# A change to a kernel

A Trainium2 kernel in raw Bass. Each change is traced through the code before it is run; then its result is given, and at the end why.

## The inputs

From the reference program:

~~~python
kernel_name = 'mk_perceiver_d2_seqx_r2_0c2e60'
~~~

The reference program's inputs, by name, type and shape:

~~~text
x: float32 [4, 128, 512]
ctx_1024: float32 [4, 2048, 512]
L0_xattn_Wq: float32 [512, 512]
L0_xattn_bq: float32 [512]
L0_xattn_Wk: float32 [512, 512]
L0_xattn_bk: float32 [512]
L0_xattn_Wv: float32 [512, 512]
L0_xattn_bv: float32 [512]
L0_xattn_Wo: float32 [512, 512]
L0_xattn_bo: float32 [512]
L0_attn_W_in: float32 [2320, 512]
L0_attn_conv_w: float32 [1280, 4]
L0_attn_conv_b: float32 [1280]
L0_attn_dt_bias: float32 [16]
L0_attn_A_log: float32 [16]
L0_attn_D_param: float32 [16]
L0_attn_norm_w: float32 [1024]
L0_attn_W_out: float32 [512, 1024]
L0_ffn_gate_w: float32 [8, 512]
L0_ffn_gate_b: float32 [8]
L0_ffn_expert_bias: float32 [8]
L0_ffn_w1: float32 [8, 512, 2048]
L0_ffn_b1: float32 [8, 2048]
L0_ffn_w2: float32 [8, 2048, 512]
L0_ffn_b2: float32 [8, 512]
L1_xattn_w_q: float32 [512, 512]
L1_xattn_b_q: float32 [512]
L1_xattn_w_kv: float32 [512, 1024]
L1_xattn_b_kv: float32 [1024]
L1_xattn_w_out: float32 [512, 512]
L1_xattn_b_out: float32 [512]
L1_attn_Wq: float32 [512, 512]
L1_attn_bq: float32 [512]
L1_attn_Wk: float32 [512, 512]
L1_attn_bk: float32 [512]
L1_attn_Wv: float32 [512, 512]
L1_attn_bv: float32 [512]
L1_attn_Wo: float32 [512, 512]
L1_attn_bo: float32 [512]
L1_ffn_gate_w: float32 [8, 512]
L1_ffn_w_gate: float32 [8, 256, 512]
L1_ffn_w_up: float32 [8, 256, 512]
L1_ffn_w_down: float32 [8, 512, 256]
~~~

## The kernel

This version passes the check below. Parts that the changes do not touch are left out, as marked.

~~~python
from contextlib import ExitStack
import math
import concourse.bass as bass
from concourse import mybir
F32 = mybir.dt.float32
ALU = mybir.AluOpType
ACT = mybir.ActivationFunctionType
AX = mybir.AxisListType
P = 128
B = 4
T = B * P
D = 512
KD = D // P
# ... lines 14 to 17 left out
H = 16
DK = D // H
G = H // 4
DI = 1024
NS = 128
HD = 64
CB = (DI + 2 * NS) // P
TAPS = 4
# ... lines 26 to 31 stand in the diff
EPS = 1e-5
# ... lines 33 to 39 stand in the diff
NCOL = _n
ROW = {}
_n = 0
for _name, _w in (("bo0", D), ("bv1", D), ("bo1", D), ("bv2", D), ("bo2", D),
# ... lines 44 to 48 left out
class Tiles:
    def __init__(self, sems, plan, banks=8):
        self.ready, self.read = sems[0], {"act": sems[1], "dve": sems[2]}
        self.banks = banks
        self.number, self.reader, self.count = {}, {}, {}
# ... lines 54 to 60 left out
    def bank(self, key):
        return self.number[key] % self.banks
    def wait_free(self, pe, key):
        n = self.number[key] - self.banks
        if n >= 0:
            old = self.keys[n]
            pe.wait_ge(self.read[self.reader[old]], self.count[old])
    def wait_ready(self, eng, key):
        eng.wait_ge(self.ready, self.number[key] + 1)
    def wait_read(self, eng, key):
        eng.wait_ge(self.read[self.reader[key]], self.count[key])
    def signal(self, key):
        return self.read[self.reader[key]]
def build(nc, a, out):
    ctx = ExitStack()
    with ctx:
        def sb(name, shape):
            return ctx.enter_context(nc.sbuf_tensor(name, shape, F32))
        def sem(name):
            return ctx.enter_context(nc.semaphore(name))
        F32R = mybir.dt.float32r
        def overlay(name, at, shape, dt=F32):
            size = 4 * math.prod(shape[1:])
            assert at + size <= OVERLAY, name
            return nc.alloc_sbuf_tensor_at(name, shape, dt, offset=overlay_at + at)
        X = sb("X", [P, B, D])
        xn = sb("xn", [P, B, D])
        cols = sb("cols", [P, NCOL])
        bv0 = sb("bv0", [P, D])
        heads_of = sb("heads_of", [P, 4])
        ident = sb("ident", [P, P])
        ones8 = sb("ones8", [E, P])
        ramp8 = sb("ramp8", [P, E])
# ... lines 94 to 98 left out
        onehot = sb("onehot", [P, B, E])
# ... lines 100 to 106 left out
        KB = 1024
# ... lines 108 to 126 left out
        arena = overlay("arena", 0, [P, ARENA])
        xnT = overlay("xnT", 136 * KB, [P, KD, T])
        rows = overlay("rows", 144 * KB, [P, NROW])
        choiceT = overlay("choiceT", 165 * KB, [E, T])
        choiceE = overlay("choiceE", 167 * KB, [E, 2, T])
        dts = overlay("dts", 171 * KB, [P, 10, B * H])
# ... lines 133 to 138 stand in the diff
            v = arena[0:dt_p, at * 512:at * 512 + n]
            if len(shape) == 2:
                v = v.rearrange("p (a b) -> p a b", a=shape[0])
            if len(shape) == 3:
                v = v.rearrange("p (a b c) -> p a b c", a=shape[0], b=shape[1])
            return v
# ... lines 145 to 156 left out
        GT = part(35, B, P)
        gated = part(48, B, DI)
        gT = part(38, DI // P, T)
# ... lines 160 to 188 stand in the diff
        def row(name):
            return rows[:, ROW[name][0]:ROW[name][1]]
        consts_made = sem("consts_made")
# ... lines 192 to 200 left out
        s2 = [sem("s2_ready"), sem("s2_act"), sem("s2_dve")]
# ... lines 202 to 207 left out
        masks_made = sem("masks_made")
# ... lines 209 to 238 left out
        gated_ready = sem("gated_ready")
        sq_ready = sem("sq_ready")
        dtx_ready = sem("dtx_ready")
        w1_loaded = [sem(f"w1_loaded{n}") for n in range(NW)]
# ... lines 243 to 256 stand in the diff
        sm_probs = sem("sm_probs")
        csum_ready = sem("csum_ready")
        attn_ready = [sem("attn_readyA"), sem("attn_readyB"), sem("attn_readyC")]
# ... lines 260 to 262 left out
        choiceT_ready = sem("choiceT_ready")
        choice_row = sem("choice_row")
        spread = sem("spread")
# ... lines 266 to 271 stand in the diff
        sp_waited = sem("sp_waited")
        def turn_plan(st):
            return [((st, "turn", b), "act") for b in range(B)]
        plan1 = turn_plan("n0") + [(("q0", m), "dve") for m in range(G)]
        tiles1 = Tiles(s1, plan1)
        plan2 = turn_plan("a0") + [(("o0", b), "dve") for b in range(B)] + turn_plan("n1")
# ... lines 278 to 281 left out
        plan2 += [(("gt", b), "dve") for b in range(B)]
        SEG = [(b, q) for b in range(B) for q in range(4)]
        for n, (b, q) in enumerate(SEG):
            plan2 += [(("seg", b, q), "act")]
            if n % 4 == 3:
                plan2 += [(("y", b, 0), "dve"), (("y", b, 1), "dve")]
# ... lines 288 to 294 stand in the diff
            p += [(("k" + st, m), "act") for m in range(G)] + [(("v" + st, b), "dve") for b in range(B)]
            if st == "3":
                p += [("row0", "act")]
# ... lines 298 to 307 left out
        tiles3 = Tiles(s3, plan3)
# ... lines 309 to 320 left out
        def _(sp):
            def wait_in_loop(semaphore, value):
                sp.wait_ge(semaphore, value)
                sp.sem_inc(sp_waited, 1)
            sp.dma_start(X[:], a["x"].rearrange("b p d -> p b d")).then_inc(x_loaded, 16)
            sp.dma_start(cols[:], a["cols"]).then_inc(consts_loaded, 16)
            sp.dma_start(bv0[:], a["bv0"]).then_inc(consts_loaded, 16)
            sp.dma_start(wq0[:], a["wq0"]).then_inc(w0_loaded, 16)
            sp.dma_start(w_raw[:], a["w_kv0"]).then_inc(w_loaded, 16)
            for j in range(NZB):
                sp.dma_start(ctx_raw[:, j], a["ctxT"][0, j]).then_inc(ctx_loaded[j], 16)
            with sp.Fori(0, B - 1) as b:
                for j in range(NZB):
                    wait_in_loop(kv_tile, b * 2 * H + (PROLOGUE + tiles_before(8 + j) + 1))
                    sp.dma_start(ctx_raw[:, j], a["ctxT"][bass.ds(b + 1, 1), j].rearrange("o p k z -> (o p) k z"))\
                      .then_inc(ctx_loaded[j], 16)
            sp.wait_ge(kv_tile, PROLOGUE + 2 * H * B - 12)
            sp.dma_start(wo0, a["wo0"]).then_inc(wo0_loaded, 16)
            for dst, src in ((w_xbc, "w_xbc"), (w_zdt, "w_zdt"), (w_out, "w_out")):
# ... lines 340 to 370 stand in the diff
        def _(pool):
            def near_diagonal(m, start, keep, fill, pattern, channel, made, count):
                pool.memset(m, start).then_inc(made, 1)
                pool.wait_ge(made, count)
                pool.affine_select(out=m, in_=m, compare_op=keep, fill=fill, base=0, pattern=pattern,
                                   channel_multiplier=channel).then_inc(made, 1)
# ... lines 377 to 391 left out
            def split_queries(n, q):
                mask = heads_of[:].unsqueeze(2).to_broadcast([P, 4, P])
                pool.sem_inc(pool_step, 1)
                pool.tensor_tensor(q_hi[:], q, mask, ALU.mult).then_inc(q_hi_made, 1)
                pool.wait_ge(q_hi_made, n + 1)
                pool.sem_inc(pool_step, 1)
                pool.tensor_tensor(q_lo[:], q, q_hi[:].bitcast(F32), ALU.subtract).then_inc(q_rest_made, 1)
                pool.wait_ge(q_rest_made, n + 1)
                pool.tensor_tensor(q_lo[:], q_lo[:].bitcast(F32), mask, ALU.mult).then_inc(q_ready, 1)
# ... lines 401 to 420 left out
            with pool.Fori(0, B - 1) as b:
                batch_splits(b, False)
            batch_splits(B - 1, True)
            pool.wait_ge(o_written, B * G + 2)
# ... lines 425 to 430 stand in the diff
        @block.scalar
        def _(act):
            steps = [0]
            def step(ins):
                steps[0] += 1
                ins.then_inc(act_step, 1)
                act.wait_ge(act_step, steps[0])
# ... lines 438 to 441 left out
            def turn_read(tiles, st, dst):
                for b in range(B):
                    tiles.wait_ready(act, (st, "turn", b))
                    act.activation(dst[:, :, b * P:(b + 1) * P],
                                   ps[:, tiles.bank((st, "turn", b))].rearrange("p (k t) -> p k t", k=KD),
                                   ACT.Copy).then_inc(tiles.read["act"], 1)
            rstd_start(0)
            act.wait_ge(w_loaded, 16)
            for n in range(2):
                act.activation(w_hi[:, n], w_raw[:, n], ACT.Copy).then_inc(w_hi_made, 1)
# ... lines 452 to 457 left out
            def exps(s, i):
                act.wait_ge(max_ready, s + 1)
                act.wait_ge(turned, 4 * s + 4)
                for c in range(2):
                    act.activation(probs[:, c * 1024:(c + 1) * 1024],
                                   ps[:, 2 * c:2 * c + 2].rearrange("p a z -> p (a z)"), ACT.Exp,
                                   bias=negmax[:, i % 2, 0:1], accum_out=rsum[:, (i // 4) % 2, i % 4, c:c + 1])\
# ... lines 465 to 512 left out
            for n, (b, f) in enumerate([(b, f) for b in range(B) for f in range(2)]):
# ... lines 514 to 516 left out
                act.activation(sig[:, n % 4], ps[:, tiles2.bank(("z", b, f))], ACT.Sigmoid).then_inc(z_sig, 1)
# ... lines 518 to 524 left out
            for b in range(B):
                for f in range(2):
                    tiles2.wait_ready(act, ("xt", b, f))
                    act.activation(xtok[:, b, f * 512:(f + 1) * 512], ps[:, tiles2.bank(("xt", b, f))],
                                   ACT.Copy).then_inc(tiles2.read["act"], 1)
            for n, (b, q) in enumerate(SEG):
# ... lines 531 to 533 left out
                act.activation(decay[:, n % 4], ps[:, tiles2.bank(("seg", b, q))], ACT.Exp)\
                   .then_inc(tiles2.read["act"], 1)
            for b in range(B):
                act.wait_ge(gated_ready, b + 1)
                step(act.activation(sqj, gated[:, b], ACT.Square, accum_out=small[:, 4, b:b + 1]))
            act.sem_inc(sq_ready, 1)
# ... lines 540 to 542 left out
            for b in range(B):
                for f in range(2):
                    tiles2.wait_ready(act, ("gturn", b, f))
                    act.activation(gT[:, 4 * f:4 * f + 4, b * P:(b + 1) * P],
                                   ps[:, tiles2.bank(("gturn", b, f))].rearrange("p (k t) -> p k t", k=4),
                                   ACT.Copy).then_inc(tiles2.read["act"], 1)
            rstd_start(2)
# ... lines 550 to 563 stand in the diff
                for m in range(G):
                    tiles3.wait_ready(act, ("k" + st, m))
                    act.activation(kT[:, m], ps[:, tiles3.bank(("k" + st, m))], ACT.Identity,
                                   bias=col(kbias, m)).then_inc(tiles3.read["act"], 1)
                if st == "3":
# ... lines 569 to 572 left out
                    ins.then_inc(tiles3.read["act"], 1)
                for b in range(B):
                    for g in range(G):
                        n = b * G + g
                        base = 0 if st == "3" else B * G
                        act.wait_ge(sm_scaled, base + n + 1)
                        if n >= 1 or st == "4":
                            act.wait_ge(sm_probs, base + n)
                        act.activation(pr[:, n % 4], sc[:, n % 4], ACT.Exp).then_inc(sm_exp, 1)
# ... lines 582 to 584 left out
                        act.activation(prT[:, n % 4], ps[:, tiles3.bank(("t" + st, b, g))], ACT.Copy)\
                           .then_inc(tiles3.read["act"], 1)
# ... lines 587 to 608 left out
        def _(dve):
            steps = [0]
            def step(ins):
                steps[0] += 1
                ins.then_inc(dve_step, 1)
                dve.wait_ge(dve_step, steps[0])
# ... lines 615 to 668 left out
            def context_sum(batch, n):
                j, k = n // 2, slice(n % 2 * 2, n % 2 * 2 + 2)
                dve.wait_ge(ctx_loaded[j], batch * 16 + 16)
                dst = csum_blk[:, j, k] if isinstance(batch, int) else \
# ... lines 673 to 686 left out
            def group_output(n, g, batch):
                def own(ins, k):
# ... lines 689 to 694 left out
                dst = xn[:, batch, g * P:(g + 1) * P] if isinstance(batch, int) else \
                    xn[:, bass.ds(batch, 1), g * P:(g + 1) * P].rearrange("p o t -> p (o t)")
                dve.tensor_tensor(dst.rearrange("p (h d) -> p h d", h=4),
                                  ps[:, 6, g % 2 * P:(g % 2 + 1) * P].rearrange("p (h d) -> p h d", h=4),
                                  osum[:, 2].unsqueeze(2).to_broadcast([P, 4, DK]), ALU.mult).then_inc(o_written, 1)
# ... lines 700 to 724 left out
            with dve.Fori(0, B - 1) as b:
                for i in range(1, H + 1):
                    head(b * H + i, i, b * 2 * H + (PROLOGUE + tiles_before(i)), b)
            for i in range(1, H + 1):
# ... lines 729 to 735 stand in the diff
                tiles2.wait_ready(dve, ("dt", b))
                dve.tensor_tensor(dts[:, 0, b * H:(b + 1) * H], ps[:, tiles2.bank(("dt", b)), 0:H],
                                  row("dt_bias"), ALU.add).then_inc(tiles2.read["dve"], 1)
            tiles2.wait_read(dve, ("dt", B - 1))
            step(dve.tensor_scalar(dts[:, 8], dts[:, 0], -1.0, None, ALU.mult))
            dve.tensor_tensor(dts[:, 1], dts[:, 0], dts[:, 8], ALU.max).then_inc(dt_in, 1)
            dve.wait_ge(dt_step_act, 1)
            dve.tensor_scalar(dts[:, 3], dts[:, 2], 1.0, None, ALU.add).then_inc(dt_in, 1)
# ... lines 744 to 757 left out
            for n, (b, f) in enumerate([(b, f) for b in range(B) for f in range(2)]):
                dve.wait_ge(z_sig, n + 1)
                dve.tensor_tensor(zsil[:, b, f * 512:(f + 1) * 512], ps[:, tiles2.bank(("z", b, f))],
                                  sig[:, n % 4], ALU.mult).then_inc(tiles2.read["dve"], 1)
            preb = pre.rearrange("p m (b t) -> p m b t", b=B)
            def silu(m):
                dve.wait_ge(conv_sig, m + 1)
                dve.tensor_tensor(conv[:, m], conv[:, m], sig[:, m % 4], ALU.mult).then_inc(conv_ready, 1)
# ... lines 766 to 769 left out
                step(dve.tensor_scalar(cm, preb[:, m, :, 0:P], col("conv_w", m * TAPS), None, ALU.mult))
                for k in range(1, TAPS):
                    step(dve.scalar_tensor_tensor(cm, preb[:, m, :, k:k + P], col("conv_w", m * TAPS + k), cm,
                                                  ALU.mult, ALU.add))
                dve.tensor_scalar(cm, cm, col("conv_b", m), None, ALU.add).then_inc(conv_acc, 1)
# ... lines 775 to 820 left out
            dve.tensor_scalar(small[:, 5], small[:, 4], 1.0 / DI, EPS, ALU.mult, ALU.add).then_inc(dt_in, 1)
            dve.wait_ge(sq_ready, 2)
            newton(small[:, 5], small[:, 6], small[:, 7])
            for b in range(B):
                dve.scalar_tensor_tensor(gated[:, b], gated[:, b], small[:, 6, b:b + 1], row("norm_w"),
                                         ALU.mult, ALU.mult).then_inc(gated_ready, 1)
            add_output(tiles2, "mo")
            layernorm(2)
            def gating(tiles, st, bias):
                for b in range(B):
                    tiles.wait_ready(dve, (st, b))
                    o = slice(b * E, (b + 1) * E)
                    src = ps[:, tiles.bank((st, b)), 0:E]
# ... lines 834 to 837 left out
                    ins.then_inc(tiles.read["dve"], 1)
# ... lines 839 to 847 left out
                step(dve.tensor_tensor(view(2), view(0), topv[:, 0].unsqueeze(2).to_broadcast([P, B, E]),
                                       ALU.is_equal))
                step(dve.tensor_tensor(view(3), view(2), ramp8[:].unsqueeze(1).to_broadcast([P, B, E]), ALU.mult))
                step(dve.tensor_reduce(topv[:, 2], view(3), AX.X, ALU.max))
                step(dve.tensor_tensor(view(1), view(3), topv[:, 2].unsqueeze(2).to_broadcast([P, B, E]),
# ... lines 853 to 875 stand in the diff
                    tiles3.wait_ready(dve, ("q" + st, m))
                    dve.tensor_scalar(qT[:, m], ps[:, tiles3.bank(("q" + st, m))], col(qbias, m),
                                      1.0 if st == "3" else QSCALE, ALU.add, ALU.mult)\
                       .then_inc(tiles3.read["dve"], 1)
                for b in range(B):
                    tiles3.wait_ready(dve, ("v" + st, b))
                    dve.tensor_tensor(vt[:, b], ps[:, tiles3.bank(("v" + st, b))], row(vbias), ALU.add)\
                       .then_inc(tiles3.read["dve"], 1)
                if st == "4":
# ... lines 885 to 887 left out
                    dve.memset(v0[0:1], 0.0).then_inc(o_ready, 1)
                S4 = lambda v: v.rearrange("p (h z) -> p h z", h=4)
                base = 0 if st == "3" else B * G
                for b in range(B):
                    for g in range(G):
                        n = b * G + g
                        tiles3.wait_ready(dve, ("s" + st, b, g))
                        src = ps[:, tiles3.bank(("s" + st, b, g))]
                        s4, mx = sc[:, n % 4], negmax[:, n % 2]
                        if st == "3":
                            step(dve.tensor_tensor(S4(s4), S4(src), causal[:], ALU.add))
                            step(dve.tensor_reduce(mx, S4(s4), AX.X, ALU.max))
                            dve.tensor_tensor(S4(s4), S4(s4), mx.unsqueeze(2).to_broadcast([P, 4, P]),
                                              ALU.subtract).then_inc(sm_scaled, 1)
                        else:
                            step(dve.tensor_reduce(mx, S4(src), AX.X, ALU.max))
                            dve.tensor_tensor(S4(s4), S4(src), mx.unsqueeze(2).to_broadcast([P, 4, P]),
                                              ALU.subtract).then_inc(sm_scaled, 1)
                        dve.wait_ge(sm_scaled, base + n + 1)
                        dve.sem_inc(tiles3.read["dve"], 1)
# ... lines 908 to 916 left out
                    src = ps[:, tiles3.bank(("pv" + st, b))]
# ... lines 918 to 951 left out
            with dve.Fori(0, E // 2) as i:
                for n in range(2):
# ... lines 954 to 960 left out
                    for m in range(IB):
                        dve.wait_ge(g_sig, i * 4 + n * 2 + m + 1)
                        dve.tensor_tensor(huF[n][:, m], ps[:, m], sgF[n][:, m], ALU.mult).then_inc(hu_step, 1)
                        dve.wait_ge(hu_step, i * 4 + n * 2 + m + 1)
                        dve.wait_ge(gu_tile, i * 8 + n * 4 + m * 2 + 2)
                        dve.tensor_tensor(huF[n][:, m], huF[n][:, m], ps[:, 2], ALU.mult).then_inc(hu_ready, 1)
            dve.wait_ge(expert_done, E + 2)
            for b in range(B):
                dve.tensor_copy(X[:, b], ps[:, 4 + b]).then_inc(y_added, 1)
        @block.tensor
        def _(pe):
            def turn(tiles, st, src, wait):
                for b in range(B):
# ... lines 974 to 978 left out
                    ins.then_inc(tiles.ready, 1)
            def by_channel(tiles, key, w, m, xT, width=P):
# ... lines 981 to 984 left out
                ins.then_inc(tiles.ready, 1)
            def by_token(tiles, key, xT, b, w, lo, hi, chunks=KD):
# ... lines 987 to 990 left out
                ins.then_inc(tiles.ready, 1)
            pe.sem_inc(kv_read, 1)
            pe.sem_inc(probs_ready, 2)
            pe.sem_inc(turned, 4)
            pe.sem_inc(probsT_read["act"], 1)
# ... lines 996 to 1003 stand in the diff
            pe.wait_ge(consts_made, 9)
            turn(tiles1, "n0", xn, lambda b: pe.wait_ge(xn_ready[0], b + 1))
            tiles1.wait_read(pe, ("n0", "turn", B - 1))
# ... lines 1007 to 1049 left out
            def values(s, i, n, q):
# ... lines 1051 to 1054 left out
                at, d = g % 2 * P + r * DK, g % 2 * P + r * DK
# ... lines 1056 to 1060 left out
            def head(s, i, n, tile, before=True, scores=True, project=True, more_values=True):
                vt, pair = value_tiles(i)
                vt = vt if more_values else []
# ... lines 1064 to 1096 left out
            for i in range(1, H + 1):
                head((B - 1) * H + i, i, (B - 1) * G, (B - 1) * 2 * H + PROLOGUE + tiles_before(i), scores=i < H,
                     project=i < H - G, more_values=i < 8)
# ... lines 1100 to 1128 left out
            for n, (b, q) in enumerate(SEG):
# ... lines 1130 to 1135 left out
                ins.then_inc(tiles2.ready, 1)
                if n % 4 == 3:
                    pe.wait_ge(dtx_ready, b + 1)
                    for f in range(2):
# ... lines 1140 to 1146 left out
                        ins.then_inc(tiles2.ready, 1)
            for b in range(B):
                pe.wait_ge(gated_ready, B + b + 1)
                for f in range(2):
# ... lines 1151 to 1155 left out
                    ins.then_inc(tiles2.ready, 1)
            for b in range(B):
                tiles2.wait_read(pe, ("gturn", b, 1))
                by_token(tiles2, ("mo", b), gT, b, w_out, 0, D, chunks=DI // P)
            turn(tiles2, "n2", xn, lambda b: pe.wait_ge(xn_ready[2], b + 1))
            tiles2.wait_read(pe, ("n2", "turn", B - 1))
            g0 = cols[:, COL["gate0"][0]:COL["gate0"][1]].rearrange("p (k e) -> p k e", k=KD)
# ... lines 1163 to 1200 stand in the diff
                    by_channel(tiles3, ("k" + st, m), wk, m, kvT)
                for b in range(B):
                    by_token(tiles3, ("v" + st, b), kvT, b, wv, 0, D)
                if st == "3":
# ... lines 1205 to 1210 left out
                    ins.then_inc(tiles3.ready, 1)
# ... lines 1212 to 1216 left out
                base = 0 if st == "3" else B * G
                for b in range(B):
                    for r in range(4):
# ... lines 1220 to 1226 left out
                        ins.then_inc(tiles3.ready, 1)
                        key = ("t" + st, b, r)
                        pe.wait_ge(sm_exp, base + n + 1)
# ... lines 1230 to 1285 left out
def _cols(v):
    return v.reshape(-1, 128).T
# ... lines 1288 to 1290 left out
def kernel(**inputs):
# ... lines 1292 to 1300 left out
    arrays = {
        "x": v["x"],
        "ctxT": ctx.reshape(B, NZB, ZB, KD, P).transpose(0, 1, 4, 3, 2),
        "ctx_head": ctx[:, :P].reshape(B, P, KD, P).transpose(3, 2, 0, 1).reshape(P, KD, T),
        "wq0": _chunks(v["L0_xattn_Wq"].T),
        "w_kv0": np.stack([_chunks(v[n].T) for n in ("L0_xattn_Wk", "L0_xattn_Wv")], axis=1),
        "bv0": np.broadcast_to(v["L0_xattn_bv"], (P, D)),
        "wo0": _chunks(v["L0_xattn_Wo"].T),
# ... lines 1309 to 1315 stand in the diff
        "woA": _chunks(v["L1_xattn_w_out"]),
        "wqB": _chunks(v["L1_attn_Wq"].T), "wkB": _chunks(v["L1_attn_Wk"].T),
        "wvB": _chunks(v["L1_attn_Wv"].T), "woB": _chunks(v["L1_attn_Wo"].T),
        "wg": v["L1_ffn_w_gate"].transpose(0, 2, 1).reshape(E, KD, P, I1).transpose(0, 2, 1, 3),
        "wu": v["L1_ffn_w_up"].transpose(0, 2, 1).reshape(E, KD, P, I1).transpose(0, 2, 1, 3),
        "wd": v["L1_ffn_w_down"].transpose(0, 2, 1).reshape(E, IB, P, D).transpose(0, 2, 1, 3),
    }
    conv_w = v["L0_attn_conv_w"].reshape(CB, P, TAPS).transpose(1, 0, 2).reshape(P, CB * TAPS)
    gates = [v[n].T.reshape(KD, P, E).transpose(1, 0, 2).reshape(P, KD * E) for n in ("L0_ffn_gate_w", "L1_ffn_gate_w")]
# ... lines 1325 to 1331 stand in the diff
        v["L0_ffn_gate_b"], v["L0_ffn_expert_bias"]])[None], (P, NROW))
    arrays = {f"in_{n}": np.ascontiguousarray(x) for n, x in arrays.items()}
    assert arrays["in_cols"].shape == (P, NCOL)
# ... lines 1335 to 1341 left out
~~~

## The check

Each version is built for the chip and then run in the instruction-level simulator with its race detector on. The run must end, and the outputs must be finite and agree with the reference within bounds. A version can fail by a data race, a semaphore race, a deadlock, NaN or inf, wrong values, a read of memory that it has not written, or a refusal by the build. The simulator fills memory that was never written with NaN and refuses most reads of bytes that still belong to an earlier tile. The race detector takes semaphore waits and drains, with what follows from them, as order. Queue order serves between TensorE's matmuls and transposes, except in the row-tile case below; on another engine it does not order a compute instruction's write after an earlier compute instruction's read, whatever the distance. It also counts as data races, when nothing orders them, two engines on one PSUM bank and 32-partition quadrant, reads included; two matmuls from different row tiles of one tiling mode into one bank and quadrant; and two Pool instructions in which different Q7 cores both read or both write the same 16 partitions, the cores being counted from each operand's start partition. A wait on an engine's compute instruction covers its earlier compute instructions. Most reads of SBUF or PSUM bytes last written under another tensor's name are refused, padding included.

## Change 1, to the kernel above

~~~diff
--- before.py
+++ after.py
@@ -26,6 +26,8 @@
 E = 8
 FF = 2048
 FQ = FF // 4
+MORE = (T - 1) // P
+TILES = E + MORE
 I1 = 256
 IB = I1 // P
 MASK = 1.0e12
@@ -33,7 +35,7 @@
 COL = {}
 _n = 0
 for _name, _w in (("bq0", 4), ("bk0", 4), ("bq1", 4), ("bk1", 4), ("bv1x", 4), ("bq2", 4), ("bk2", 4),
-                  ("conv_w", CB * TAPS), ("conv_b", CB), ("b1", E * FF // P),
+                  ("conv_w", CB * TAPS), ("conv_b", CB),
                   ("gate0", KD * E), ("gate1", KD * E)):
     COL[_name] = (_n, _n + _w)
     _n += _w
@@ -133,6 +135,14 @@
         causal = overlay("causal", 174 * KB, [P, 4, P])
         upper = overlay("upper", 176 * KB, [P, P])
         later = overlay("later", 177 * KB, [P, P])
+        count = overlay("count", 178 * KB, [P, P])
+        ones = overlay("ones", 178 * KB + 512, [P, P])
+        own = overlay("own", 179 * KB, [P, 8])
+        route = overlay("route", 180 * KB, [P, 8, 2 * E])
+        rank = overlay("rank", 181 * KB, [P, 2, B, E])
+        slot = overlay("slot", 182 * KB, [P, B])
+        expert = overlay("expert", 182 * KB + 64, [P, 4])
+        expert_int = overlay("expert_int", 182 * KB + 96, [P, 4], mybir.dt.int32)
         def part(at, *shape, dt_p=P):
             n = math.prod(shape)
             assert at * 512 + n <= ARENA, (at, shape)
@@ -160,29 +170,33 @@
         xtok = part(60, B, DI)
         sqj = part(36, DI)
         NW = 4
-        w1q = [part(4 * n, KD, FQ) for n in range(NW)]
-        w2q = [part(4 * (NW + n), 4, D) for n in range(NW)]
-        hT = [part(8 * NW + 4 * n, 4, T) for n in range(2)]
-        b2 = part(8 * NW + 8, D, dt_p=E)
-        onehotT = part(8 * NW + 9, T, dt_p=E)
-        onecol = part(8 * NW + 10, B)
-        wqA, wkA, wvA, woA = (part(4 * n, KD, D) for n in range(4))
-        wqB, wkB, wvB, woB = (part(16 + 4 * n, KD, D) for n in range(4))
-        ctx_head = part(32, KD, T)
-        qT = part(36, G, T)
-        kT = part(40, G, T)
-        vt = part(44, B, D)
-        v0 = part(48, B, D)
-        sc = part(52, 4, 4 * P)
+        w1q = [overlay(f"w1q{n}", 4 * n * (KD * FQ + 8), [P, KD * FQ + 4])[:] for n in range(NW)]
+        w2q = [part(at, 4, D) for at in (27, 31, 56, 60)]
+        hT = [part(36 + n, 4, P) for n in range(2)]
+        xg = part(38, KD, P)
+        pick = part(39, B, P)
+        put = part(40, T)
+        y_tile = part(41, D)
+        slot_row = part(42, T)
+        slot_diag = part(43, B, P)
+        b2 = part(44, D, dt_p=E)
+        onehotT = part(45, T, dt_p=E)
+        wqA, wkA, wvA, woA, ctx_head = (part(at, KD, D) for at in (17, 21, 48, 52, 64))
+        wqB, wkB, wvB, woB = (part(4 * n, KD, D) for n in range(4))
+        qT = part(25, G, T)
+        kT = part(29, G, T)
+        vt = part(33, B, D)
+        v0 = part(37, B, D)
+        sc = part(41, 4, 4 * P)
         pr = part(56, 4, 4 * P)
         prT = part(60, 4, 4 * P)
         o1 = part(64, B, D)
-        wg = [part(6 * n, KD, I1) for n in range(2)]
-        wu = [part(6 * n + 2, KD, I1) for n in range(2)]
-        wd = [part(6 * n + 4, IB, D) for n in range(2)]
-        xsT = [part(16 + 4 * n, KD, T) for n in range(2)]
-        sgF = [part(24 + 2 * n, IB, T) for n in range(2)]
-        huF = [part(28 + 2 * n, IB, T) for n in range(2)]
+        wg = [part(at, KD, I1) for at in (17, 48)]
+        wu = [part(at, KD, I1) for at in (19, 50)]
+        wd = [part(at, IB, D) for at in (21, 52)]
+        xsT = [part(25 + 4 * n, KD, T) for n in range(2)]
+        sgF = [part(33 + 2 * n, IB, T) for n in range(2)]
+        huF = [part(37 + 2 * n, IB, T) for n in range(2)]
         ps = ctx.enter_context(nc.psum_tensor("ps", [P, 8, 512], F32))
         def col(name, i=0):
             return cols[:, COL[name][0] + i:COL[name][0] + i + 1]
@@ -243,14 +257,21 @@
         w2_loaded = [sem(f"w2_loaded{n}") for n in range(NW)]
         b2_loaded = sem("b2_loaded")
         onehot_ready = sem("onehot_ready")
-        col_copied = sem("col_copied")
-        b2_product = sem("b2_product")
-        hu_step = sem("hu_step")
-        h_tile = sem("h_tile")
+        experts_known = sem("experts_known")
+        diag_ready = sem("diag_ready")
+        pick_ready = sem("pick_ready")
+        put_ready = sem("put_ready")
+        tile_step = sem("tile_step")
+        gathered = sem("gathered")
+        xg_ready = sem("xg_ready")
+        h_quarter = sem("h_quarter")
         h_written = sem("h_written")
         quarter_done = sem("quarter_done")
+        y_written = sem("y_written")
+        combined = sem("combined")
         y_added = sem("y_added")
-        wDE_loaded = sem("wDE_loaded")
+        wD_loaded = sem("wD_loaded")
+        wE_loaded = sem("wE_loaded")
         o_ready = sem("o_ready")
         sm_scaled = sem("sm_scaled")
         sm_exp = sem("sm_exp")
@@ -266,6 +287,7 @@
         xs_ready = sem("xs_ready")
         gu_tile = sem("gu_tile")
         g_sig = sem("g_sig")
+        hu_step = sem("hu_step")
         hu_ready = sem("hu_ready")
         expert_done = sem("expert_done")
         stored = sem("stored")
@@ -288,7 +310,7 @@
         plan2 += [(("gturn", b, f), "act") for b in range(B) for f in range(2)]
         plan2 += [(("mo", b), "dve") for b in range(B)]
         plan2 += turn_plan("n2") + [(("gate0", b), "dve") for b in range(B)]
-        plan2 += [("oneT", "act")]
+        plan2 += [("rank", "dve"), ("oneT", "act"), ("slot_row", "dve")]
         tiles2 = Tiles(s2, plan2)
         def small_plan(st):
             p = turn_plan("n" + st) + [(("q" + st, m), "dve") for m in range(G)]
@@ -340,31 +362,39 @@
                 sp.dma_start(dst, a[src]).then_inc(wB_loaded, 16)
             sp.wait_ge(o_written, B * G + 2)
             sp.dma_start(rows[:], a["rows"]).then_inc(rows_loaded, 16)
-            sp.wait_ge(tiles2.ready, tiles2.number[("mo", B - 1)] + 1)
+            def quarter_loads(e, q):
+                sp.dma_start(w1q[q], a["w1"][bass.ds(e, 1), q].rearrange("o p f -> (o p) f"))\
+                  .then_inc(w1_loaded[q], 16)
+                sp.dma_start(w2q[q], a["w2"][bass.ds(e, 1), q].rearrange("o p k f -> (o p) k f"))\
+                  .then_inc(w2_loaded[q], 16)
+            sp.wait_ge(gated_ready, B)
+            for q in range(4):
+                quarter_loads(0, q)
             sp.wait_ge(tiles2.read["dve"], tiles2.count[("mo", B - 1)])
             sp.dma_start(b2, a["b2"]).then_inc(b2_loaded, 16)
-            with sp.Fori(0, E) as e:
+            for dst, src in ((ctx_head, "ctx_head"), (wqA, "wqA"), (wkA, "wkA"), (wvA, "wvA"), (woA, "woA")):
+                sp.dma_start(dst, a[src]).then_inc(wD_loaded, 16)
+            def tile_loads(t, e):
                 for q in range(4):
-                    wait_in_loop(quarter_done, e * 4 + q + 1)
-                    sp.dma_start(w1q[q % NW], a["w1"][bass.ds(e, 1), q].rearrange("o p k f -> (o p) k f"))\
-                      .then_inc(w1_loaded[q % NW], 16)
-                    sp.dma_start(w2q[q % NW], a["w2"][bass.ds(e, 1), q].rearrange("o p k f -> (o p) k f"))\
-                      .then_inc(w2_loaded[q % NW], 16)
-            sp.wait_ge(quarter_done, 4 * E + NW)
-            sp.wait_ge(y_added, E + 1)
-            sp.dma_start(ctx_head, a["ctx_head"]).then_inc(wDE_loaded, 16)
-            for dst, src in ((wqA, "wqA"), (wkA, "wkA"), (wvA, "wvA"), (woA, "woA"),
-                             (wqB, "wqB"), (wkB, "wkB"), (wvB, "wvB"), (woB, "woB")):
-                sp.dma_start(dst, a[src]).then_inc(wDE_loaded, 16)
+                    wait_in_loop(h_written, t * 4 + q + 1)
+                    wait_in_loop(quarter_done, t * 4 + q + 1)
+                    quarter_loads(e, q)
+            with sp.Fori(1, E) as t:
+                tile_loads(t, t)
+            sp.wait_ge(experts_known, 1)
+            with sp.Fori(E, TILES) as t:
+                tile_loads(t, sp.value_load(expert_int[0:1, bass.ds(t - E, 1)], min_val=0, max_val=E - 1))
+            sp.wait_ge(h_written, 4 * TILES + 4)
+            for dst, src in ((wqB, "wqB"), (wkB, "wkB"), (wvB, "wvB"), (woB, "woB")):
+                sp.dma_start(dst, a[src]).then_inc(wE_loaded, 16)
             sp.wait_ge(tiles3.ready, tiles3.number[("o3", B - 1)] + 1)
-            sp.wait_ge(tiles3.ready, tiles3.number[("o4", B - 1)] + 1)
             with sp.Fori(0, E // 2) as i:
                 for n in range(2):
                     wait_in_loop(expert_done, i * 2 + n + 1)
                     for dst, src in ((wg[n], "wg"), (wu[n], "wu"), (wd[n], "wd")):
                         sp.dma_start(dst, a[src][bass.ds(i * 2 + n, 1)].rearrange("o p k f -> (o p) k f"))\
                           .then_inc(wF_loaded[n], 16)
-            sp.wait_ge(y_added, E + 1 + B)
+            sp.wait_ge(y_added, 2 * B)
             sp.dma_start(out.rearrange("b p d -> p b d"), X[:]).then_inc(stored, 16)
             sp.wait_ge(stored, 16)
         @block.gpsimd
@@ -425,6 +455,11 @@
             near_diagonal(upper[:], 1.0, ALU.is_ge, 0.0, [[1, P]], -1, masks_made, 1)
             near_diagonal(later[:], 1.0, ALU.is_gt, 0.0, [[-1, P]], 1, masks_made, 3)
             near_diagonal(causal[:], 0.0, ALU.is_gt, -MASK, [[0, 4], [-1, P]], 1, masks_made, 5)
+            pool.memset(ones[:], 1.0).then_inc(masks_made, 1)
+            pool.iota(count[:], [[1, P]], base=0, channel_multiplier=0, allow_small_or_imprecise_dtypes=True)\
+                .then_inc(masks_made, 1)
+            pool.iota(own[:], [[0, 8]], base=0, channel_multiplier=1, allow_small_or_imprecise_dtypes=True)\
+                .then_inc(masks_made, 1)
             pool.wait_ge(tiles2.ready, tiles2.number[("o0", B - 1)] + 1)
             pool.memset(pre.rearrange("p m (b t) -> p m b t", b=B)[:, :, :, 0:TAPS - 1], 0.0)\
                 .then_inc(pad_zero, 1)
@@ -550,14 +585,19 @@
             turn_read(tiles2, "n2", xnT)
             tiles2.wait_ready(act, "oneT")
             act.activation(onehotT, ps[0:E, tiles2.bank("oneT")], ACT.Copy).then_inc(tiles2.read["act"], 1)
-            with act.Fori(0, E) as e:
+            def tile_tokens(t):
+                act.wait_ge(gathered, t + 1)
+                act.activation(xg, ps[:, 3].rearrange("p (k s) -> p k s", k=KD), ACT.Copy).then_inc(xg_ready, 1)
+            tile_tokens(0)
+            with act.Fori(0, TILES) as t:
                 for q in range(4):
-                    act.wait_ge(quarter_done, e * 4 + q - 1 + NW)
+                    act.wait_ge(h_quarter, t * 4 + q + 1)
+                    act.wait_ge(quarter_done, t * 4 + q + 3)
                     for m in range(4):
-                        act.wait_ge(h_tile, e * 16 + q * 4 + m + 1)
-                        act.activation(hT[q % 2][:, m], ps[:, m % 2], ACT.Relu,
-                                       bias=cols[:, bass.ds(e * 16 + (COL["b1"][0] + 4 * q + m), 1)])\
-                           .then_inc(h_written, 1)
+                        ins = act.activation(hT[q % 2][:, m], ps[:, q % 2, m * P:(m + 1) * P], ACT.Relu,
+                                             bias=w1q[q][:, KD * FQ + m:KD * FQ + m + 1])
+                    ins.then_inc(h_written, 1)
+                tile_tokens(t + 1)
             def small_attention(st, norm, kbias, wait_w):
                 rstd_start(norm)
                 turn_read(tiles3, "n" + st, xnT)
@@ -729,7 +769,7 @@
                 head((B - 1) * H + i, i, (B - 1) * 2 * H + PROLOGUE + tiles_before(i), B - 1, scores=i < H,
                      project=i < H - G, values=i < 8, more_context=False)
             dve.wait_ge(rows_loaded, 16)
-            dve.wait_ge(masks_made, 6)
+            dve.wait_ge(masks_made, 9)
             add_output(tiles2, "o0", "bo0")
             layernorm(1)
             for b in range(B):
@@ -853,23 +893,68 @@
                                        ALU.is_equal))
             gating(tiles2, "gate0", True)
             dve.tensor_copy(onehot[:].rearrange("p b e -> p (b e)"), gat[:, 1]).then_inc(onehot_ready, 1)
-            dve.wait_ge(onehot_ready, 1)
-            with dve.Fori(0, E) as e:
-                dve.wait_ge(y_added, e + 1)
-                dve.tensor_copy(onecol, onehot[:, :, bass.ds(e, 1)].rearrange("p b o -> p (b o)"))\
-                   .then_inc(col_copied, 1)
-                dve.wait_ge(col_copied, e + 1)
-                dve.wait_ge(quarter_done, (e + 1) * 4 + NW)
-                for b in range(B):
-                    ins = dve.scalar_tensor_tensor(X[:, b], ps[:, 4 + b], onecol[:, b:b + 1], X[:, b],
-                                                   ALU.mult, ALU.add)
-                ins.then_inc(y_added, 1)
-            for b in range(B):
-                dve.wait_ge(b2_product, b + 1)
-                if b == 0:
-                    dve.wait_ge(y_added, E + 1)
-                ins = dve.tensor_tensor(X[:, b], ps[:, b], X[:, b], ALU.add)
-            step(ins)
+            bank = tiles2.bank("rank")
+            R = ps[:, bank, 0:B * E].rearrange("p (b e) -> p b e", b=B)
+            tokens, extra, jump = route[:, 0, 0:E], route[:, 1, 0:E], route[:, 4, 0:E]
+            def by_batch(v):
+                return v.unsqueeze(1).to_broadcast([P, B, E])
+            step(dve.memset(route[:, 2:4], 0.0))
+            tiles2.wait_ready(dve, "rank")
+            step(dve.tensor_copy(tokens, ps[:, bank, B * E:(B + 1) * E]))
+            step(dve.tensor_scalar(extra, tokens, float(P), None, ALU.is_gt))
+            for m in range(2, MORE + 1):
+                step(dve.scalar_tensor_tensor(extra, tokens, float(m * P), extra, ALU.is_gt, ALU.add))
+            step(dve.tensor_copy(route[:, 2, E:2 * E], extra))
+            for at, d in ((2, 1), (3, 2), (2, 4)):
+                step(dve.tensor_tensor(route[:, 5 - at, E:2 * E], route[:, at, E:2 * E],
+                                       route[:, at, E - d:2 * E - d], ALU.add))
+            upto = route[:, 3, E:2 * E]
+            v = route[:, 5:5 + MORE, 0:E]
+            step(dve.tensor_tensor(v, upto.unsqueeze(1).to_broadcast([P, MORE, E]),
+                                   count[:, 0:MORE].unsqueeze(2).to_broadcast([P, MORE, E]), ALU.is_le))
+            step(dve.tensor_reduce(expert[:, 0:MORE], v, AX.X, ALU.add))
+            step(dve.tensor_scalar(expert[:, 0:MORE], expert[:, 0:MORE], E - 1.0, None, ALU.min))
+            dve.tensor_copy(expert_int[:, 0:MORE], expert[:, 0:MORE]).then_inc(experts_known, 1)
+            step(dve.tensor_tensor(jump, upto, extra, ALU.subtract))
+            step(dve.scalar_tensor_tensor(jump, jump, -1.0, ramp8[:], ALU.add, ALU.add))
+            step(dve.tensor_scalar(rank[:, 0], R, float(P), None, ALU.is_gt))
+            step(dve.tensor_tensor(rank[:, 0], rank[:, 0], by_batch(jump), ALU.mult))
+            step(dve.tensor_tensor(rank[:, 0], rank[:, 0], by_batch(ramp8[:]), ALU.subtract))
+            dve.scalar_tensor_tensor(rank[:, 1], rank[:, 0], float(P), R, ALU.mult, ALU.add)\
+               .then_inc(tiles2.read["dve"], 1)
+            tiles2.wait_read(dve, "rank")
+            step(dve.tensor_tensor(rank[:, 0], rank[:, 1], onehot[:], ALU.mult))
+            step(dve.tensor_reduce(slot[:], rank[:, 0], AX.X, ALU.add))
+            step(dve.tensor_scalar(slot[:], slot[:], E * P - 1.0, None, ALU.add))
+            dve.tensor_tensor(slot_diag, ident[:].unsqueeze(1).to_broadcast([P, B, P]),
+                              slot[:].unsqueeze(2).to_broadcast([P, B, P]), ALU.mult).then_inc(diag_ready, 1)
+            def pick_tile():
+                dve.tensor_tensor(pick, count[:].unsqueeze(1).to_broadcast([P, B, P]),
+                                  slot[:].unsqueeze(2).to_broadcast([P, B, P]), ALU.is_equal).then_inc(pick_ready, 1)
+            def put_tile():
+                dve.tensor_scalar(put, slot_row, own[:, 0:1], None, ALU.is_equal).then_inc(put_ready, 1)
+            pick_tile()
+            tiles2.wait_ready(dve, "slot_row")
+            dve.tensor_copy(slot_row, ps[:, tiles2.bank("slot_row")]).then_inc(tiles2.read["dve"], 1)
+            tiles2.wait_read(dve, "slot_row")
+            put_tile()
+            with dve.Fori(0, TILES) as t:
+                dve.wait_ge(gathered, t + 1)
+                dve.wait_ge(pick_ready, t + 1)
+                dve.tensor_scalar(slot[:], slot[:], -float(P), None, ALU.add).then_inc(tile_step, 1)
+                dve.wait_ge(tile_step, t * 2 + 1)
+                pick_tile()
+                dve.wait_ge(quarter_done, t * 4 + 8)
+                dve.wait_ge(combined, t + 1)
+                dve.tensor_copy(y_tile, ps[:, 2]).then_inc(y_written, 1)
+                dve.wait_ge(combined, t + 2)
+                dve.wait_ge(put_ready, t + 1)
+                dve.tensor_scalar(own[:, 0:1], own[:, 0:1], float(P), None, ALU.add).then_inc(tile_step, 1)
+                dve.wait_ge(tile_step, t * 2 + 2)
+                put_tile()
+            for b in range(B):
+                dve.tensor_copy(X[:, b], ps[:, 4 + b]).then_inc(y_added, 1)
+            dve.wait_ge(y_added, B)
             def small_attention(st, norm, qbias, vbias, obias):
                 layernorm(norm)
                 for m in range(G):
@@ -996,8 +1081,9 @@
             pe.sem_inc(probsT_read["dve"], 1)
             pe.sem_inc(o_written, 2)
             pe.sem_inc(quarter_done, NW)
-            pe.sem_inc(h_written, 2)
-            pe.sem_inc(y_added, 1)
+            pe.sem_inc(h_written, 4)
+            pe.sem_inc(y_written, 1)
+            pe.sem_inc(combined, 1)
             pe.sem_inc(expert_done, 2)
             pe.sem_inc(spread, 2)
             pe.sem_inc(hu_ready, 4)
@@ -1163,38 +1249,71 @@
             for b in range(B):
                 by_token(tiles2, ("gate0", b), xnT, b, g0, 0, E)
             pe.wait_ge(onehot_ready, 1)
+            tiles2.wait_free(pe, "rank")
+            for b in range(B + 1):
+                out_b = ps[:, tiles2.bank("rank"), b * E:(b + 1) * E]
+                for n in range(min(b, B - 1) + 1):
+                    ins = pe.matmul(out_b, upper[:] if n == b else ones[:], onehot[:, n],
+                                    start=(n == 0), stop=(n == min(b, B - 1)))
+            ins.then_inc(tiles2.ready, 1)
             tiles2.wait_free(pe, "oneT")
             for b in range(B):
                 ins = pe.transpose(ps[0:E, tiles2.bank("oneT"), b * P:(b + 1) * P], onehot[:, b], ident[:])
             ins.then_inc(tiles2.ready, 1)
+            def gather(t):
+                pe.wait_ge(pick_ready, t + 1)
+                for k in range(KD):
+                    for b in range(B):
+                        ins = pe.matmul(ps[:, 3, k * P:(k + 1) * P], xn[:, b, k * P:(k + 1) * P], pick[:, b],
+                                        start=(b == 0), stop=(b == B - 1))
+                ins.then_inc(gathered, 1)
+            def hidden(t, q):
+                pe.wait_ge(w1_loaded[q], t * 16 + 16)
+                pe.wait_ge(h_written, t * 4 + q + 3)
+                for m in range(4):
+                    for k in range(KD):
+                        ins = pe.matmul(ps[:, q % 2, m * P:(m + 1) * P], w1q[q][:, k * FQ + m * P:k * FQ + (m + 1) * P],
+                                        xg[:, k], start=(k == 0), stop=(k == KD - 1))
+                ins.then_inc(h_quarter, 1)
+            def project(t, q):
+                pe.wait_ge(w2_loaded[q], t * 16 + 16)
+                pe.wait_ge(h_written, t * 4 + q + 5)
+                if q == 0:
+                    pe.wait_ge(y_written, t + 1)
+                for m in range(4):
+                    ins = pe.matmul(ps[:, 2], hT[q % 2][:, m], w2q[q][:, m],
+                                    start=(q == 0 and m == 0), stop=(q == 3 and m == 3))
+                ins.then_inc(quarter_done, 1)
+            pe.wait_ge(diag_ready, 1)
+            tiles2.wait_free(pe, "slot_row")
+            pe.matmul(ps[:, tiles2.bank("slot_row")], ones[:], slot_diag.rearrange("p b t -> p (b t)"),
+                      start=True, stop=True).then_inc(tiles2.ready, 1)
             tiles2.wait_read(pe, "oneT")
-            tiles2.wait_read(pe, ("gate0", B - 1))
-            with pe.Fori(0, E) as e:
+            tiles2.wait_read(pe, "slot_row")
+            gather(0)
+            pe.wait_ge(b2_loaded, 16)
+            for b in range(B):
+                pe.matmul(ps[:, 4 + b], ident[:], X[:, b], start=True, stop=False)
+                pe.matmul(ps[:, 4 + b], onehotT[:, b * P:(b + 1) * P], b2, start=False, stop=True)
+            with pe.Fori(0, TILES) as t:
+                pe.wait_ge(xg_ready, t + 1)
+                hidden(t, 0)
                 for q in range(4):
-                    pe.wait_ge(w1_loaded[q % NW], (e + 1) * 16)
-                    for m in range(4):
-                        pe.wait_ge(h_written, e * 16 + q * 4 + m + 1)
-                        for k in range(KD):
-                            ins = pe.matmul(ps[:, m % 2], w1q[q % NW][:, k, m * P:(m + 1) * P], xnT[:, k],
-                                            start=(k == 0), stop=(k == KD - 1))
-                        ins.then_inc(h_tile, 1)
-                    if q == 0:
-                        pe.wait_ge(y_added, e + 1)
-                    pe.wait_ge(w2_loaded[q % NW], (e + 1) * 16)
-                    pe.wait_ge(h_written, e * 16 + q * 4 + 4 + 2)
-                    for b in range(B):
-                        for m in range(4):
-                            ins = pe.matmul(ps[:, 4 + b], hT[q % 2][:, m, b * P:(b + 1) * P], w2q[q % NW][:, m],
-                                            start=(q == 0 and m == 0), stop=(q == 3 and m == 3))
-                    ins.then_inc(quarter_done, 1)
-            pe.wait_ge(b2_loaded, 16)
-            for b in range(B):
-                pe.matmul(ps[:, b], onehotT[:, b * P:(b + 1) * P], b2, start=True, stop=True)\
-                  .then_inc(b2_product, 1)
+                    if q < 3:
+                        hidden(t, q + 1)
+                    project(t, q)
+                gather(t + 1)
+                pe.wait_ge(y_written, t + 2)
+                pe.wait_ge(put_ready, t + 1)
+                for b in range(B):
+                    ins = pe.matmul(ps[:, 4 + b], put[:, b * P:(b + 1) * P], y_tile, start=False, stop=False,
+                                    skip_group_check=True)
+                ins.then_inc(combined, 1)
+            pe.wait_ge(xg_ready, TILES + 1)
             def small_attention(st, norm, wq, wk, wv, wo, kvT):
                 turn(tiles3, "n" + st, xn, lambda b: pe.wait_ge(xn_ready[norm], b + 1))
                 tiles3.wait_read(pe, ("n" + st, "turn", B - 1))
-                pe.wait_ge(wDE_loaded, 9 * 16)
+                pe.wait_ge(*((wD_loaded, 5 * 16) if st == "3" else (wE_loaded, 4 * 16)))
                 for m in range(G):
                     by_channel(tiles3, ("q" + st, m), wq, m, xnT)
                 for m in range(G):
@@ -1309,7 +1428,8 @@
         "w_xbc": _chunks(w_in[:, d_xbc:d_dt]),
         "w_zdt": _chunks(np.concatenate([w_in[:, :DI], w_in[:, d_dt:]], axis=1)),
         "w_out": _chunks(v["L0_attn_W_out"].T),
-        "w1": v["L0_ffn_w1"].reshape(E, KD, P, 4, FQ).transpose(0, 3, 2, 1, 4),
+        "w1": np.concatenate([v["L0_ffn_w1"].reshape(E, KD, P, 4, FQ).transpose(0, 3, 2, 1, 4).reshape(E, 4, P, KD * FQ),
+                              v["L0_ffn_b1"].reshape(E, 4, 4, P).transpose(0, 1, 3, 2)], axis=3),
         "w2": v["L0_ffn_w2"].reshape(E, 4, 4, P, D).transpose(0, 1, 3, 2, 4),
         "b2": v["L0_ffn_b2"],
         "wqA": _chunks(v["L1_xattn_w_q"]), "wkA": _chunks(kvw[:, :D]), "wvA": _chunks(kvw[:, D:]),
@@ -1325,7 +1445,7 @@
     arrays["cols"] = np.concatenate([
         _cols(v["L0_xattn_bq"]), _cols(v["L0_xattn_bk"]), _cols(v["L1_xattn_b_q"]), _cols(kvb[:D]), _cols(kvb[D:]),
         _cols(v["L1_attn_bq"]), _cols(v["L1_attn_bk"]), conv_w, _cols(v["L0_attn_conv_b"]),
-        _cols(v["L0_ffn_b1"].reshape(-1)), *gates], axis=1)
+        *gates], axis=1)
     arrays["rows"] = np.broadcast_to(np.concatenate([
         v["L0_xattn_bo"], kvb[D:], v["L1_xattn_b_out"], v["L1_attn_bv"], v["L1_attn_bo"],
         v["L0_attn_norm_w"], np.repeat(v["L0_attn_D_param"], HD), v["L0_attn_dt_bias"], v["L0_attn_A_log"],
~~~

### Trace

1. Hunks in order.
   - Constants: `MORE` = 511//128 = 3, `TILES` = 11. `b1` leaves `cols` (128 columns).
   - Overlays `count` to `expert_int`, at 178 KB to 182 KB + 112 B.
   - Arena map: `w1q` becomes named overlays; `xg`, `pick`, `put`, `y_tile`, `slot_row`, `slot_diag` are added; `w2q`, `hT`, most attention parts and the last-FFN parts move.
   - Semaphores: tile semaphores added; `wDE_loaded` split; `hu_step` moved.
   - `plan2`: gains `rank` and `slot_row`.
   - SP: earlier first loads, tile loads, an expert read by `value_load`.
   - Pool: `ones`, `count`, `own`. ACT: `tile_tokens` and the hidden loop.
   - DVE: mask wait 9, routing, tile loop, X copies.
   - PE: pre-increments, rank, gather, hidden, project, combine. Host: `w1` with its bias, `cols`.

2. Does `w1q` fit under `part(17)`? Stride is 4*(2048+8) = 8224 B and size 4*2052 = 8208 B, so the last ends at 32880. Unit 17 starts at 34816. The 16 spare bytes separate neighbours, and 8224 is a multiple of 32. The DMA writes all 2052 columns under the `w1q` name before any read; `wqB` to `woB` later rewrite units 0 to 15 under `arena` before their reads. Host shape is [E,4,P,2048+4], and bias column m is `b1` of chunk m. Closed.

3. Other placement. During the tiles: 17-24, 48-55, 64-67 (wD); 27-34, 56-63 (`w2q`); 36-45 (small parts). None overlap. In attention, `o1` at 64 shares with `ctx_head`; the k3 and v3 matmuls that read `ctx_head` precede pv3 on PE, and a wait on a later PE instruction covers them. The new overlays reach 186,480 B; `OVERLAY` is in left-out lines, so its assertion cannot be evaluated. Lines 145 to 156 hide some old parts, so what the first `quarter_loads` overwrite is only partly visible: `xtok` (60-67) feeds work that precedes `gated_ready` = 4, while `gated` and `gT` at 48-55 and 38-45 are not touched then.

4. Masks: three `near_diagonal` calls give 6, then three more give 9, matching `dve.wait_ge(masks_made, 9)`. PE's rank matmuls read `upper` and `ones` only after `onehot_ready`, issued by DVE past that wait. Closed.

5. Rank matmuls: b = 0..4 write columns b*8; for b = 4 all four terms use `ones`, giving totals. For b < 4, `upper` keeps t >= s, an inclusive rank R. Groups share a bank but run one after another, so a later start flag clearing the bank's bits hurts no open group. DVE order in `plan2` is gate0, rank, slot_row, as executed.

6. Routing arithmetic. `extra` counts tokens above 128, 256, 384. The prefix goes 2→3 (shift 1), 3→2 (shift 2), 2→3 (shift 4), with zeros from the memset at columns 0 to 7; `upto` is row 3. Expert j is the count of `upto <= j`, capped at 7. Is `ramp8` 0..7 or 8..1? Its initialising line is left out; the max-selection use fits 8-e. Then R <= 128 gives slot 128e+R-1, and R = 129 gives 128*(8+excl). Sum of extras never exceeds 3. Each dependent DVE operation passes through `step` or its own wait.

7. `slot_diag` is read from `slot`, which the loop later rewrites. Does DVE order that write? Skill pages give no such cover by queue order. PE waits `diag_ready` before `gather(0)`, and DVE waits `gathered` 1 before the subtract; closed. `pick` likewise waits `pick_ready` t+1.

8. Hidden loop, g = 4t+q. `h_written` starts at 4.
   - `hidden` waits g+3, the count once quarter g-2 has been read from bank q%2.
   - `project` waits g+5, so `hT` of g is written.
   - ACT waits `quarter_done` g+3, the count after project g-2, before reusing `hT`.
   - g = 0: 3, 5, 3 against initial 4 and 4. g = 21: 24, 26, 24. g = 43: 46, 48, 46, and 48 = 4*11+4 is the final SP wait.

   All agree.

9. Loads at t = 1, q = 0: SP waits `h_written` 5 and `quarter_done` 5, so the matmul, the ACT bias read and `w2q` reads are over. Each load semaphore is waited at 16(t+1), and the next DMA on it follows consumption. Last t = 10: waits 41 to 44. For t >= 8 `expert_int` is known after `experts_known`; indices 0..2 were written.

10. Tile ends. `gather(t+1)` waits `pick_ready` t+2; DVE makes that after `gathered` t+1, with no need of this tile's result, so no cycle appears. Bank 3 is free because PE took `xg_ready` t+1 first, and ACT overwrites `xg` only after `gathered` t+2, which follows all hidden matmuls of t on PE. `y_tile` waits `quarter_done` 4t+8, and `combined` t+1 before rewriting. Bank 2 waits `y_written` t+1. `put` changes after `combined` t+2 and the `tile_step` waits 2t+1, 2t+2. At t = 10 gather(11) and `xg_ready` 12 both complete.

11. Do banks 4 to 7 keep their sums? `ident` times X starts each bank, `b2` adds with `start=False`, then eleven combines add with `start=False`. The Trainium skill's PSUM page says last-matmul marking has no effect and that a matmul without `first_mm` adds where bits are set; no start flag touches those banks in the loop. The `onehotT` matmul has 8 rows at row 0 beside a 128-row one: the page's measured conflict is between row tiles of one mode, which these are not.

12. Bank entry to the loop: PE waits oneT (ACT) and slot_row (DVE); rank and gate0 reads precede slot_row on DVE. Exit: DVE waits `combined` 12, copies X, then waits `y_added` 4 before `layernorm`, which rewrites `xn` after gather(11) is covered. SP's final `y_added` target 8 is 4+4. PE's tiles3 use of banks 4 to 7 follows `xn_ready`, hence the copies.

13. Last FFN: `wg`, `wu`, `wd` overwrite 17-22 and 48-53 after o3, the last reader of the A weights; attention 4 uses 0-15. `xsT` and later parts overwrite attention buffers; the writers of `xsT` and `sgF` are in left-out lines, after gate1 by design of the plan.

14. New operands: `tensor_scalar` with a [P,1] scalar on SBUF, one PSUM input per DVE operation, and GpSimd touching SBUF only. `iota` on GpSimd is listed as its work.

15. No fault follows from the printed lines. The riskiest access is the early reload of `w1q[q]` beside ACT's bias read, closed by `wait_in_loop(h_written, t * 4 + q + 1)`. Residual risk sits in the unseen arena parts, `OVERLAY` and `ramp8`. The forecast is that the version passes.

Verdict before the run: it passes the check (chance of passing: 77 in 100).

### Result

The version passed the check.

## Why change 1 passed

A near version failed with a data race:

~~~text
PsumBankConflict: PSUM bank conflict (core 0): PE WRITE(ps) and the earlier Activation READ(ps) both use PSUM bank 3, partitions 0-31, and nothing orders them: the earlier instruction is Activation instruction #446 and engine PE is only synchronized with Activation instructions through #445.
Prior Instruction I-1381 : ACT Activation wait:S[s2_ready]>=92 out=[dt.float32@arena_67_set+23040:[[34816, 8], [1, 512]]] in=[dt.float32@ps_set+1536:[[4096, 8], [1, 512]], 0, 1, 0] func=ActivationFunctionType.Copy  update:S[s2_act]++1
[cut]
~~~

From that version to this one:

~~~diff
--- before.py
+++ after.py
@@ -1289,7 +1289,7 @@
             pe.matmul(ps[:, tiles2.bank("slot_row")], ones[:], slot_diag.rearrange("p b t -> p (b t)"),
                       start=True, stop=True).then_inc(tiles2.ready, 1)
+            tiles2.wait_read(pe, "oneT")
             tiles2.wait_read(pe, "slot_row")
             gather(0)
-            tiles2.wait_read(pe, "oneT")
             pe.wait_ge(b2_loaded, 16)
             for b in range(B):
~~~

The place where the near version broke is the first write of PSUM bank 3 by the gather. The near version's message shows the ACT `oneT` read with `wait:S[s2_ready]>=92`. Since `wait_ready` asks for `self.number[key] + 1`, `oneT` is number 91, and 91 % 8 = 3. Its input offset 1536 = 3 × 512 agrees. `gather(0)` writes `ps[:, 3, ...]`, the same bank.

Between the `oneT` transposes and `gather(0)`, the near version waits on `diag_ready` and on the read of `slot_row`, both signalled by DVE, and through `wait_free` on tile 84, which is older than `oneT`; inside the gather it waits on `pick_ready`, also DVE. None of these follows from ACT's `oneT` copy. PE was therefore synchronized with Activation only through #445, while the read is #446. The message names that pair.

Here `tiles2.wait_read(pe, "oneT")` stands before `gather(0)`, so the copy into `onehotT` has finished before bank 3 is written. `slot_row` is number 92, bank 4, and its own wait covers the later write of `ps[:, 4 + b]` for b = 0.

The rule that two engines may not touch one bank and quadrant unordered comes from the check's text and the message. The Trainium skill's PSUM page gives it for the chip too, where it raises `PSUM_COLLISION`.

The trace in hindsight. Step 12 decided it by naming the wait on `oneT`, but it gave no bank number, and step 10's account of bank 3 starts only with `xg_ready`. The collision with `gather(0)` was thus closed without being seen, and step 15 ranked the `w1q` reload as riskiest instead. Steps 3, 6 and 13 rested partly on left-out lines: `OVERLAY`, the old arena parts, the start of `ramp8`, and the writers of `xsT` ("by design of the plan"). The pass settles those for the simulator. The counts recomputed hold: 46, 48, 46 at g = 43, and `combined` 12 at the last tile.

To carry over. When a change writes a fixed PSUM bank right after rotating tiles, work out each last tile's number modulo the banks, and check that a wait that covers that tile's read comes before the first fixed write.
